# A change to a kernel

A Trainium2 kernel in raw Bass. Each change is traced through the code before it is run; then its result is given, and at the end why.

## The inputs

From the reference program:

~~~python
kernel_name = 'mk_vit_tower_d1_tok_img256_r4_34f72c'
~~~

The reference program's inputs, by name, type and shape:

~~~text
x: float32 [16, 1, 128, 512]
L0_tok_W: float32 [64, 64]
L0_tok_b: float32 [64]
L0_tok_pos_embed: float32 [1, 1024, 64]
L0_attn_Wk: float32 [64, 64]
L0_attn_bk: float32 [64]
L0_attn_Wq: float32 [64, 64]
L0_attn_bq: float32 [64]
L0_attn_Wv: float32 [64, 64]
L0_attn_bv: float32 [64]
L0_attn_Wr: float32 [64, 64]
L0_attn_br: float32 [64]
L0_ffn_gate_w: float32 [64, 16]
L0_ffn_gate_b: float32 [16]
L0_ffn_w1: float32 [16, 64, 128]
L0_ffn_w2: float32 [16, 64, 128]
L0_ffn_w3: float32 [16, 128, 64]
~~~

## The kernel

This version passes the check below. Parts that the changes do not touch are left out, as marked.

~~~python
from collections import namedtuple
from contextlib import ExitStack
import concourse.bass as bass
from concourse import mybir
F32 = mybir.dt.float32
F32R = mybir.dt.float32r
BF16 = mybir.dt.bfloat16
U32 = mybir.dt.uint32
ACT = mybir.ActivationFunctionType
ALU = mybir.AluOpType
AX_X = mybir.AxisListType.X
P = 128
IMAGES, MELS, FRAMES = 16, 128, 512
PATCH = 8
E = 64
TOKENS = (MELS // PATCH) * (FRAMES // PATCH)
HEAD = 8
HEADS2 = P // HEAD
EXPERTS, HIDDEN = 16, 128
EPS = 1e-5
PAIRS = IMAGES // 2
BLOCKS = TOKENS // P
COLS = 2 * BLOCKS
PIECE = 3
# ... lines 25 to 31 stand in the diff
GROUPS_ALL = START[PAIRS]
TILES = GROUP * max(GROUPS)
assert GROUP * min(GROUPS) * P >= 2 * 2 * TOKENS + (EXPERTS - 1) * (P - 1)
assert PIECES <= P and TILES >= (COLS * PIECES + EXPERTS * (TILE_PIECES - 1)) // TILE_PIECES
SLOTS = TILES * R
SPARE = -(-SLOTS // (PIECE * PIECES))
DRAM_PIECES = (SPARE + COLS) * PIECES
BOTH = 512
assert PIECE * PIECES <= BOTH and SLOTS * BOTH < 2 ** 23 and (SPARE + COLS) * PIECE < 256
ROUTE_RING = 3
MIXW = E + 1
ATT = ((0, 3), (3, 6), (6, 8))
BIG = 3.0e38
# ... lines 45 to 75 stand in the diff
ALONG = {4: ("att_ps_ready", 6), 8: ("k_ps_ready", 3), 12: ("logits_ps_ready", 2)}
APART = PAIRS - 2
SPAN = SUMS[-1][-1] + STORED + 1
def step_of(m, k):
    return BEGUN[m] + k - (AHEAD if m == 1 and k < 4 else 1 if m == 2 and k < 1 else 0)
# ... lines 81 to 86 left out
def nth(m):
    return sum(n < m for n in PIECED)
# ... lines 89 to 96 left out
def vit_kernel(nc, x, tok_w, tok_b, pos, wk, bk, wq, bq, wv, bv, wr, br, gate_w, gate_b, w1, w2, w3, out):
    xi_dram = nc.dram_tensor("xi_scratch", (2, 2, TOKENS, E), F32, kind="Internal").ap()
    pieces_dram = [nc.dram_tensor(f"rows_scratch{n}", (DRAM_PIECES, PIECE * 2 * E), F32, kind="Internal").ap() for n in range(3)]
    rows_dram = [d.rearrange("c (i e) -> (c i) e", i=PIECE)[0:SLOTS, :] for d in pieces_dram]
    y_dram = [nc.dram_tensor(f"y_scratch{n}", (SLOTS, E), F32, kind="Internal").ap() for n in range(3)]
    with ExitStack() as ctx:
        def sb(name, shape, dt=F32):
            return ctx.enter_context(nc.sbuf_tensor(name, shape, dt))
        def bank(name, width=512):
            return ctx.enter_context(nc.psum_tensor(name, [P, width], F32))
        def sem(name):
            return ctx.enter_context(nc.semaphore(name))
        ident = sb("ident", [P, P])
# ... lines 110 to 120 left out
        piece_id = sb("piece_id", [P, 1])
# ... lines 122 to 124 left out
        to_piece = sb("to_piece", [P, 2, 2, COLS, EXPERTS], BF16)
# ... lines 126 to 128 left out
        tiles_to_piece = sb("tiles_to_piece", [EXPERTS + 1, COLS, EXPERTS], BF16)
# ... lines 130 to 155 left out
        x_cols0 = sb("x_cols0", [P, PATCH, P])
        squares = sb("squares", [P, 2 * BLOCKS * E])
# ... lines 158 to 164 left out
        base0 = sb("base0", [P, BLOCKS, 2, E])
# ... lines 166 to 189 left out
        ssq2 = sb("ssq2", [P, COLS])
# ... lines 191 to 194 left out
        logits = sb("logits", [P, COLS, EXPERTS])
# ... lines 196 to 201 left out
        odds = sb("odds", [P, COLS])
# ... lines 203 to 206 left out
        tiles = sb("tiles", [EXPERTS, 1])
        tiles_all = sb("tiles_all", [EXPERTS + 1, P], BF16)
# ... lines 209 to 211 left out
        counted_all = sb("counted_all", [P, 2, P], BF16)
        ends = sb("ends", [EXPERTS, 1])
        past = sb("past", [EXPERTS, TILES])
        owner = [sb(f"owner{n}", [1, TILES], U32) for n in range(3)]
# ... lines 216 to 224 left out
        place_f = sb("place_f", [P, 2, COLS])
        both, slot_u = slots_u[:, 0].bitcast(U32), slots_u[:, 1].bitcast(U32)
# ... lines 227 to 233 stand in the diff
        rows_all = sb("rows_all", [P, 3, GROUP, 2, E])
        rows = [rows_all[:, n] for n in range(3)]
# ... lines 236 to 241 left out
        hid = [hid_all[:, n] for n in range(2)]
        hidT_all = sb("hidT_all", [P, 2, GROUP * P])
# ... lines 244 to 252 stand in the diff
        hx = (hx0[:, :], hid_all[:, :, :, :].rearrange("p n j h -> p (n j h)"))
        sums = sb("sums", [P, 4, TOKENS])
        w12_in = sums[:, :, :].rearrange("p a (e n h) -> p (a e) n h", n=2, h=HIDDEN)
        def rows_of(place):
            return place.rearrange("p (t b e) -> p t b e", b=2, e=E)
        y_of = [[rows_of(sums[:, r, :]), rows_of(place)] for r, place in enumerate((hx0[:, :], kexp[:, :]))]
# ... lines 259 to 263 left out
        turn_ps = bank("turn_ps")
        h_ps = bank("h_ps", 1024)
        hidT_ps = bank("hidT_ps")
        y_ps = bank("y_ps")
        wide_ps = bank("wide_ps", 1024)
        side_ps = bank("side_ps")
        wides, sides = (wide_ps, h_ps), (side_ps, hidT_ps)
        names = """const_ready tok_in_done tok_spread_done tok_turned tok_centered w_patch_done pos_loaded pos_done
# ... lines 272 to 282 left out
            piece_from_ready based route_gated gates_ps_ready gates_turned y_ps_summed
            rowsT_ps_ready rowsT_ready h_done tanh_done twice_done hid_done hidT_ps_ready hidT_ready y_done y_ready
            part_ready gated_ready result_ready""".split()
        S = {n: sem(n) for n in names}
        xi_stored = [sem(f"xi_stored{b}") for b in range(2)]
# ... lines 288 to 294 stand in the diff
        rows_zeroed = [sem(f"rows_zeroed{n}") for n in range(3)]
        block = ctx.enter_context(nc.Block())
# ... lines 297 to 304 left out
        def sums_at(s):
            for m in range(PAIRS):
                for q in range(QUARTERS):
                    if s == SUMS[m][q]:
                        yield m, q
# ... lines 310 to 316 stand in the diff
                eng.wait_ge(S[name], count)
        def wait_on(eng, signal, count):
            if count > 0:
                eng.wait_ge(signal, count)
# ... lines 321 to 324 left out
        def part_of(m, n):
            t0, t1 = ATT[n]
            wide, side = wides[second(m)], sides[second(m)]
            src = (wide[:, 0:512], wide[:, 512:1024], side[:, :])[n]
# ... lines 329 to 339 stand in the diff
        def x_half(m, b, par):
            return x[2 * m + b, 0].rearrange("(t i2) f -> t i2 f", i2=2 * PATCH)[:, par * PATCH:(par + 1) * PATCH, :]
        @block.sync
        def _(sp):
            def small(dst, src, signal="small_in"):
                sp.dma_start(dst, src).then_inc(S[signal], 16)
            def load_x(m):
                wait(sp, "x_turned", used(m))
# ... lines 348 to 437 left out
        def _(pool):
# ... lines 439 to 448 left out
            ready(gp.affine_select(out=ident[:, :], in_=ident[:, :], compare_op=ALU.not_equal, fill=1.0,
                                   base=0, pattern=[[-1, P]], channel_multiplier=1))
            hm = head_mask[:, :].rearrange("p (g j) -> p g j", j=HEAD)
            ready(gp.affine_select(out=hm, in_=hm, compare_op=ALU.is_ge, fill=0.0,
                                   base=0, pattern=[[-HEAD, HEADS2], [0, HEAD]], channel_multiplier=1))
            bm = block_mask[:, :]
            ready(gp.affine_select(out=image_mask[:, 0:1], in_=image_mask[:, 0:1], compare_op=ALU.is_ge, fill=0.0,
                                   base=E - 1, pattern=[[0, 1]], channel_multiplier=-1))
            ready(gp.affine_select(out=image_mask[:, 1:2], in_=image_mask[:, 1:2], compare_op=ALU.is_ge, fill=0.0,
                                   base=-E, pattern=[[0, 1]], channel_multiplier=1))
            pool.wait_ge(S["const_ready"], 9)
            ready(gp.affine_select(out=hm, in_=hm, compare_op=ALU.is_ge, fill=0.0,
                                   base=HEAD - 1, pattern=[[HEAD, HEADS2], [0, HEAD]], channel_multiplier=-1))
# ... lines 462 to 465 left out
            ready(gp.affine_select(out=before_f, in_=ones[:, :], compare_op=ALU.is_ge, fill=0.0,
                                   base=-1, pattern=[[1, P]], channel_multiplier=-1))
            ready(gp.affine_select(out=upto[:, :], in_=ones[0:EXPERTS, 0:EXPERTS], compare_op=ALU.is_ge, fill=0.0,
                                   base=0, pattern=[[1, EXPERTS]], channel_multiplier=-1))
            def sort_consts():
# ... lines 471 to 485 left out
                for n in range(2):
                    step(gp.affine_select(out=in_col[:, n], in_=in_col[:, n], compare_op=ALU.is_ge, fill=0.0,
                                          base=-n * P, pattern=[[EXPERTS, COLS], [1, EXPERTS]], channel_multiplier=-1))
                    step(gp.affine_select(out=at_col[:, n], in_=at_col[:, n], compare_op=ALU.not_equal, fill=1.0,
                                          base=n * P, pattern=[[-EXPERTS, COLS], [-1, EXPERTS]], channel_multiplier=1))
                step(gp.affine_select(out=tiles_f[0], in_=tiles_f[0], compare_op=ALU.is_ge, fill=0.0,
                                      base=-1, pattern=[[0, COLS], [1, EXPERTS]], channel_multiplier=-1))
                step(gp.affine_select(out=tiles_f[1], in_=tiles_f[1], compare_op=ALU.not_equal, fill=float(TILE_PIECES),
                                      base=0, pattern=[[0, COLS], [-1, EXPERTS]], channel_multiplier=1))
                pool.wait_ge(S["same_expert_ready"], 1)
                for n in range(2):
                    step(gp.affine_select(out=before_cols[:, n], in_=same_expert[:, :].unsqueeze(1).broadcast_to([P, COLS, EXPERTS]),
                                          compare_op=ALU.is_ge, fill=0.0,
                                          base=-1 - n * P, pattern=[[EXPERTS, COLS], [0, EXPERTS]], channel_multiplier=-1))
                stepped()
                last = EXPERTS - 1
# ... lines 502 to 509 left out
                step(gp.affine_select(out=tiles_f[1][:, :, last], in_=tiles_f[1][:, :, last], compare_op=ALU.is_ge, fill=-float(TILE_PIECES),
                                      base=-EXPERTS, pattern=[[0, COLS]], channel_multiplier=1))
# ... lines 512 to 514 left out
                step(gp.affine_select(out=tiles_f[1][:, :, last], in_=tiles_f[1][:, :, last], compare_op=ALU.not_equal, fill=0.0,
                                      base=-last, pattern=[[0, COLS]], channel_multiplier=1))
# ... lines 517 to 530 left out
            def scatter_place(m):
                if m >= 3:
                    wait(pool, "rowsT_ps_ready", START[m - 2])
                else:
# ... lines 535 to 545 stand in the diff
                    wait(pool, "place_ready", m + 1)
                    wait(pool, "z_split", m + 1)
# ... lines 548 to 554 left out
            def gather(m, j):
# ... lines 556 to 563 left out
                if j == 0 and apart(m):
                    wait(pool, "att_ps_ready", 3 * PAIRS)
# ... lines 566 to 568 left out
            def gather_pieces(m, j):
# ... lines 570 to 576 left out
                gp.indirect_dma_start(y_pieces[j][0:PIECES, :], None, y_dram[m % 3].rearrange("(c i) e -> c (i e)", i=PIECE),
                                      bass.IndirectOffsetOnAxis(ap=piece_from[0:PIECES, j:j + 1], axis=0)).then_inc(gathered[0][q], 16)
# ... lines 579 to 590 left out
            for s in range(SPAN):
                if 0 <= s - LAG < GROUPS_ALL:
                    wait(pool, "rowsT_ps_ready", min(s - LAG + 2, GROUPS_ALL))
                for half in (2 * s - 1, 2 * s):
                    for m, j in routes_at(half):
                        scatter_pieces(m, j)
# ... lines 597 to 603 stand in the diff
        @block.scalar
        def _(act):
            sc = nc.scalar
            def turn_x(m):
                wait_on(act, x_loaded[second(m)], 64 if m < 2 else 64 * m)
                wait(act, "mean_ps_ready", used(m))
                sc.activation(x_cols[second(m)].rearrange("p j (r f) -> p r f j", r=2),
                              x_in[second(m)].rearrange("p r (f j) -> p r f j", j=PATCH), ACT.Copy).then_inc(S["x_turned"], 1)
            def attend(m, k):
                plan, wide_ps = PLANS[m], wides[second(m)]
                if k == plan.kexp:
# ... lines 615 to 617 left out
                    sc.activation(kexp[:, :], wide_ps[:, :], ACT.Exp, bias=kshift[:, 0:1], accum_out=ksum[:, 0:1]).then_inc(S["k_exp"], 1)
                if k == plan.squares:
                    wait(act, "logits_ps_ready", used(m))
# ... lines 621 to 666 left out
            def turn(g):
# ... lines 668 to 670 left out
                sc.activation(rowsT[g % 2][:, 0:GROUP * w], turn_ps[:, 0:GROUP * w], ACT.Copy).then_inc(S["rowsT_ready"], 1)
# ... lines 672 to 681 left out
            def copy_hidT(g):
                wait(act, "hidT_ps_ready", g + 1)
                if g == 0:
                    act.wait_ge(S["h2_ready"], 3 * 2)
                wait(act, "y_done", g - 1)
                w = width(pair_of(g)[0])
                sc.activation(hidT[g % 2][:, 0:GROUP * w], hidT_ps[:, 0:GROUP * w], ACT.Copy).then_inc(S["hidT_ready"], 1)
            def copy_y(g):
                wait(act, "y_done", g + 1)
                wait_on(act, y_stored[g % 2], 16 * (g // 2))
# ... lines 692 to 709 stand in the diff
                before = summed_there(m)
                if before >= 0:
                    wait(act, "gated_ready", QUARTERS * before + q + 1)
                if n and q == 0:
                    for b in range(2):
                        act.wait_ge(xi_stored[b], 16 * PAIRS)
# ... lines 716 to 725 left out
            for s in range(SPAN):
# ... lines 727 to 730 left out
                    copy_y(g - 3)
                for m, k in steps_at(s):
# ... lines 733 to 744 stand in the diff
                    if step_of(m, 0) - 1 == s:
                        turn_x(m)
# ... lines 747 to 753 stand in the diff
            ve = nc.vector
            def setup_first():
# ... lines 756 to 761 left out
                ve.tensor_reduce(tok_mean[:, :], src, AX_X, ALU.add).then_inc(S["tok_centered"], 1)
# ... lines 763 to 786 left out
            def setup_rest():
                count = [0]
# ... lines 789 to 811 left out
                for d in range(2):
                    half = slice(d * E, (d + 1) * E)
# ... lines 814 to 857 left out
            def attend(m, k):
                plan, wide_ps, side_ps = PLANS[m], wides[second(m)], sides[second(m)]
# ... lines 860 to 925 left out
                        ve.tensor_tensor(h2[m % RING][:, blocks], src[:, :, :, 0:E], base[second(m)][:, blocks], ALU.add).then_inc(S["h2_ready"], 1)
# ... lines 927 to 946 left out
                if k == plan.count:
                    if m in PIECED:
                        count(m)
                    else:
# ... lines 951 to 956 stand in the diff
                    find_owners(m)
            def pick(m):
                wait(dve, "logits_ps_ready", m + 1)
                ve.tensor_tensor(logits[:, :, :], sides[second(m)][:, 0:COLS * EXPERTS].rearrange("p (j e) -> p j e", e=EXPERTS),
                                 gate_bias[:, :].unsqueeze(1).broadcast_to([P, COLS, EXPERTS]), ALU.add).then_inc(S["logits_ready"], 1)
                wait(dve, "logits_ready", m + 1)
                wait(dve, "weights_done", WEIGHTS)
                wait(dve, "place_summed", 2 * m)
                wait(dve, "moved_ready", nth(m))
                for r in range(2):
                    n = 10 * m + 5 * r
                    src = (logits, others)[r]
                    ve.tensor_reduce(top[r][:, :], src[:, :, :], AX_X, ALU.max).then_inc(S["picked"], 1)
# ... lines 970 to 1000 left out
            def count(m):
# ... lines 1002 to 1010 left out
                for n in range(2):
                    ve.tensor_scalar(counted_all[:, n, :], ones[:, :], counted[:, n:n + 1], None, ALU.mult).then_inc(S["counted_spread"], 1)
            def count_tiles(m):
                if m in PIECED:
                    wait(dve, "total_ps_ready", nth(m) + 1)
                else:
                    wait(dve, "rank_ps_ready", m - nth(m) + 1)
                wait(dve, "tiles_spread", m)
                each = TILE_PIECES if m in PIECED else P
                ve.tensor_scalar(filled[:, :], sides[second(m)][0:EXPERTS, 258:259], 1.0 / each, 0.5 - 0.5 / each,
                                 ALU.mult, ALU.add).then_inc(S["tiles_ready"], 1)
                wait(dve, "tiles_ready", 3 * m + 1)
                ve.tensor_scalar(rounded[:, :], filled[:, :], MAGIC, None, ALU.add).then_inc(S["tiles_ready"], 1)
                wait(dve, "tiles_ready", 3 * m + 2)
                ve.tensor_scalar(tiles[:, :], rounded[:, :], MAGIC, None, ALU.subtract).then_inc(S["tiles_ready"], 1)
                wait(dve, "tiles_ready", 3 * m + 3)
                wait(dve, "base_ps_ready", m)
                ve.tensor_scalar(tiles_all[0:EXPERTS, :], ones[0:EXPERTS, :], tiles[:, 0:1], None, ALU.mult).then_inc(S["tiles_spread"], 1)
            def find_past(m):
                ve.tensor_copy(ends[:, :], sides[second(m)][0:EXPERTS, 259:260]).then_inc(S["ends_ready"], 1)
# ... lines 1031 to 1043 stand in the diff
                    wait(dve, "ranked", 2 * m + r + 1)
                    wait(dve, "place_ready", m)
                    wait(dve, "both_ready", nth(m))
                    ve.tensor_reduce(place_f[:, r, :], placed[r][:, :, :], AX_X, ALU.add).then_inc(S["place_summed"], 1)
                wait(dve, "place_summed", 2 * m + 2)
# ... lines 1049 to 1052 left out
                if m in PIECED:
                    ve.tensor_scalar(place[m % RING][:, :, :], both[:, :, :], BOTH.bit_length() - 1, None,
                                     ALU.logical_shift_right).then_inc(S["place_ready"], 1)
                else:
# ... lines 1057 to 1079 stand in the diff
                    i = COLS * nth(m) + j
                    wait(dve, "slot_ready", nth(m) + 1)
                    wait(dve, "piece_ps_ready", i - ROUTE_RING + 1)
                    ve.tensor_scalar(route[i % ROUTE_RING][:, :, :], slot_id[:, :, :], slot[:, 0, j:j + 1], None,
                                     ALU.is_equal).then_inc(S["route_begun"], 1)
                for j in js:
                    i = COLS * nth(m) + j
                    wait(dve, "route_begun", i + 1)
                    ve.scalar_tensor_tensor(route[i % ROUTE_RING][:, :, :], slot_id[:, :, :], slot[:, 1, j:j + 1],
                                            route[i % ROUTE_RING][:, :, :].bitcast(F32), ALU.is_equal, ALU.add).then_inc(S["route_ready"], 1)
            def find_gates(j):
                n = (PAIRS - 1) % RING
                if j == 0:
                    wait(dve, "gates_ready", PAIRS)
                    h = h2[n][:, :, :, :].rearrange("p t b e -> p (t b) e")
                    wait(dve, "squared2", PAIRS)
                    ve.tensor_tensor(h, h, mean_all[n][:, :, :].rearrange("p t b -> p (t b)").unsqueeze(2).broadcast_to([P, COLS, E]),
                                     ALU.add).then_inc(S["based"], 1)
# ... lines 1098 to 1129 left out
            def sum_up(m, q):
# ... lines 1131 to 1140 left out
                ve.tensor_tensor(result[i][:, blocks], result[i][:, blocks], h2[n][:, blocks], ALU.add).then_inc(S["result_ready"], 1)
# ... lines 1142 to 1146 left out
            for s in range(SPAN):
# ... lines 1148 to 1156 left out
                for m, k in steps_at(s):
                    attend(m, k + 0.5)
# ... lines 1159 to 1165 stand in the diff
                if 0 <= s - GATES < COLS:
                    find_gates(s - GATES)
        @block.tensor
        def _(pe):
# ... lines 1170 to 1183 left out
            def embed(m, quarter):
                wide_ps = wides[second(m)]
# ... lines 1186 to 1190 left out
                for j in range(quarter * PATCH // 4, (quarter + 1) * PATCH // 4):
                    for b in range(2):
                        half = slice(b * E, (b + 1) * E)
# ... lines 1194 to 1217 left out
            def attend(m, k):
                plan, wide_ps, side_ps = PLANS[m], wides[second(m)], sides[second(m)]
# ... lines 1220 to 1258 left out
                if k == plan.logits:
                    wait(pe, "zT_ready", m + 1)
# ... lines 1261 to 1263 left out
                    mm.then_inc(S["logits_ps_ready"], 1)
                slots = side_ps[:, 0:COLS * EXPERTS]
                if k == plan.base and m in PIECED:
                    wait(pe, "counted_spread", 2 * nth(m) + 2)
                    wait(pe, "sort_consts_ready", 1)
                    wait(pe, "same_expert_ready", 2)
                    for n in range(2):
                        te.matmul(side_ps[0:EXPERTS, 258:259], same_expert_b[:, :], counted_all[:, n, 0:1], start=(n == 0), stop=(n == 1))
                    for n in range(2):
                        te.matmul(side_ps[0:PIECES, 312:328], counted_all[:, n, 0:PIECES], to_first[:, n, :], start=(n == 0), stop=(n == 1))
                    for n in range(2):
                        te.matmul(slots, before_b[:, n, :], hot_b[:, :, :].rearrange("p j e -> p (j e)"), start=(n == 0), stop=False)
# ... lines 1276 to 1290 stand in the diff
                    te.matmul(slots, tiles_all[0:EXPERTS, :], tiles_to_rows[:, :, :].rearrange("q j e -> q (j e)"), start=False, stop=True)
                    te.matmul(side_ps[0:EXPERTS, 259:260], upto[:, :], tiles[:, :], start=True, stop=True).then_inc(S["base_ps_ready"], 1)
                if k == plan.owner:
                    wait(pe, "past_ready", m + 1)
                    wait(pe, "ranked", 2 * m + 2)
                    te.matmul(side_ps[0:1, 260:260 + TILES], ones[0:EXPERTS, 0:1], past[:, :], start=True, stop=True).then_inc(S["owner_ps_ready"], 1)
# ... lines 1297 to 1319 left out
                if k == plan.rank and m not in PIECED:
                    wait(pe, "hot_sum_ready", m - nth(m) + 1)
# ... lines 1322 to 1327 left out
                if k == plan.zturn:
                    wait(pe, "z_ready", m + 1)
                    wait(pe, "mean_ready", 3 * m + 3)
                    for t in range(BLOCKS):
# ... lines 1332 to 1353 stand in the diff
                    wait(pe, "gates_turned", COLS)
                    wait(pe, "rowsT_ready", GROUPS_ALL)
                    wait(pe, "hidT_ready", GROUPS_ALL)
                    wait(pe, "hid_done", 2 * GROUPS_ALL)
                wait_on(pe, gathered[0][q], 16 * 2 * COLS // QUARTERS * (gathers(m) - 1) + 16 * COLS // QUARTERS)
# ... lines 1359 to 1371 stand in the diff
            def load_owners(g):
                m, i = pair_of(g)
                wait(pe, "owner_ready", m + 1)
                _, experts[g] = nc.values_load_multi_w_load_instructions(owner[m % 3][0:1, i * GROUP:(i + 1) * GROUP], engines=[te.engine],
                                                                         min_val=0, max_val=EXPERTS - 1,
                                                                         skip_runtime_bounds_check_because="a count of experts, held to EXPERTS - 1 by find_owners")
            def project_in(g):
                m, i = pair_of(g)
                w = width(m)
                if g == 0:
                    load_owners(0)
                    pe.wait_ge(S["experts_ready"], 4)
                    pe.wait_ge(S["zT_ready"], 2)
                wait(pe, "rowsT_ready", g + 1)
                for i, half in enumerate(HALVES):
                    wait(pe, "hid_done", 2 * g + i - 1)
                    for j in range(half.start, half.stop):
                        for w12, first in ((w_hi, True), (w_lo, False)):
                            mm = te.matmul(h_ps[0:w, j * 256:(j + 1) * 256], rowsT[g % 2][:, j * w:(j + 1) * w],
                                           w12[:, bass.ds(experts[g][j], 1), :, :].rearrange("d a n h -> d (a n h)"), start=first, stop=not first)
# ... lines 1392 to 1394 left out
            def turn_hidden(g):
# ... lines 1396 to 1401 stand in the diff
                    mm = te.transpose(hidT_ps[:, j * w:(j + 1) * w], hid[g % 2][0:w, j, :], ident[0:w, 0:w])
                mm.then_inc(S["hidT_ps_ready"], 1)
            def project_out(g):
                w = width(pair_of(g)[0])
                wait(pe, "hidT_ready", g + 1)
# ... lines 1407 to 1412 left out
            for s in range(SPAN):
                if s == XI_OUT:
                    setup_rest()
# ... lines 1416 to 1427 stand in the diff
                    project_out(g - 2)
# ... lines 1429 to 1441 stand in the diff
        "L0_ffn_w1", "L0_ffn_w2", "L0_ffn_w3"]
# ... lines 1443 to 1456 left out
~~~

## The check

Each version is built for the chip and then run in the instruction-level simulator with its race detector on. The run must end, and the outputs must be finite and agree with the reference within bounds. A version can fail by a data race, a semaphore race, a deadlock, NaN or inf, wrong values, a read of memory that it has not written, or a refusal by the build. The simulator fills memory that was never written with NaN and refuses most reads of bytes that still belong to an earlier tile. The race detector takes semaphore waits and drains, with what follows from them, as order. Queue order serves between TensorE's matmuls and transposes, except in the row-tile case below; on another engine it does not order a compute instruction's write after an earlier compute instruction's read, whatever the distance. It also counts as data races, when nothing orders them, two engines on one PSUM bank and 32-partition quadrant, reads included; two matmuls from different row tiles of one tiling mode into one bank and quadrant; and two Pool instructions in which different Q7 cores both read or both write the same 16 partitions, the cores being counted from each operand's start partition. A wait on an engine's compute instruction covers its earlier compute instructions. Most reads of SBUF or PSUM bytes last written under another tensor's name are refused, padding included.

## Change 1, to the kernel above

~~~diff
--- before.py
+++ after.py
@@ -25,7 +25,7 @@
 PIECES = (2 * P + EXPERTS * (PIECE - 1)) // PIECE
 TILE_PIECES = P // PIECE
 R = TILE_PIECES * PIECE
-PIECED = (7,)
+PIECED = (6, 7)
 GROUP = 4
 GROUPS = tuple(13 if m in PIECED else 12 for m in range(PAIRS))
 START = tuple(sum(GROUPS[:m]) for m in range(PAIRS + 1))
@@ -45,31 +45,32 @@
 ROOT = E ** -0.5
 MAGIC = float(2 ** 23)
 Plan = namedtuple("Plan", """embed squares normed bases mean means keys kmax kexp kturn queries values qexp qsum context scales mix
-    qturn mixed attend added squares2 ssq2 normed2 zturn zparts logits pick rank odds count base tiles bases2 ends owner""")
+    qturn mixed attend added squares2 ssq2 normed2 zturn zparts logits pick rank odds count base tiles bases2 moves ends owner""")
 FIRST = Plan(embed=(0.75, 1, 1.5, 2), squares=2.5, normed=2.5, bases=3.5, mean=5.5, means=5.5, keys=4.5, kmax=4.5, kexp=5, kturn=5,
              queries=(6, 6.5, 7, 7.5), values=(6.5, 6.5, 7.5, 7.5), qexp=7.5, qsum=8, context=8, scales=8.5, mix=8.5, qturn=9, mixed=9.5,
              attend=10, added=10.5, squares2=10.5, ssq2=11, normed2=11.5, zturn=12.5, zparts=12.5, logits=13, pick=13.5,
-             rank=15, odds=15, count=15, base=15.5, tiles=None, bases2=None, ends=15.5, owner=16)
+             rank=15, odds=15, count=15, base=15.5, tiles=None, bases2=None, moves=None, ends=15.5, owner=16)
 LATER = Plan(embed=(1, 1.5, 2, 2), squares=2.5, normed=2.5, bases=3.5, mean=6.5, means=6.5, keys=5, kmax=5.5, kexp=6, kturn=6,
              queries=(7, 7.5, 8, 8.5), values=(7.5, 7.5, 8.5, 8.5), qexp=8.5, qsum=9, context=9, scales=9.5, mix=10, qturn=10, mixed=10.5,
              attend=11, added=11.5, squares2=11.5, ssq2=12, normed2=12.5, zturn=13.5, zparts=13.5, logits=14, pick=14.5,
-             rank=16, odds=15.5, count=16.5, base=17, tiles=None, bases2=None, ends=17.5, owner=18)
+             rank=16, odds=15.5, count=16.5, base=17, tiles=None, bases2=None, moves=None, ends=17.5, owner=18)
 AT_ONCE = FIRST._replace(zturn=12, logits=12.5, pick=12.5, rank=13, count=13, odds=14.5, base=13.5, ends=13.5, owner=14)
 PLANS = (AT_ONCE._replace(mean=3.5), AT_ONCE._replace(mean=2.5), FIRST,
-         LATER, LATER, LATER, LATER, LATER._replace(tiles=17.5, bases2=18, ends=18.5, owner=19))
+         LATER, LATER, LATER, LATER._replace(tiles=17.5, bases2=18.75, moves=19, ends=19.5, owner=20),
+         LATER._replace(mean=8, means=8.5, tiles=17.5, bases2=18, moves=18.5, ends=18.5, owner=19))
 XI_OUT, HX_IN, X_NEXT = 2, 3, 4
 LAST_STEP = 20
 BEGUN = (0, 6, 13, 26, 39, 52, 65, 78)
 AHEAD = 4
 LAG = 23
-ROUTES = (None, None, None, None, None, None, None, 196)
-GATES = 105
+ROUTES = {6: (169, 1), 7: (196, 2)}
+GATES = 106
 SPREAD = (6, 7, 7, 6)
 EVEN, GROUPS_NEXT = 4, 13
-SCATTER = (16, 22, 28, 44, 59, 72, 85, None)
-GATHER = (38, 51, 65, 78, 91, 102, 111, 123)
-SUMS = ([[43 + 14 * m + q for q in range(4)] for m in range(5)]
-        + [[112, 113, 114, 115], [121, 122, 122, 123], [124, 125, 126, 127]])
+SCATTER = (16, 22, 28, 44, 59, 72, None, None)
+GATHER = (38, 51, 65, 78, 86, 98, 111, 124)
+SUMS = ([[43 + 14 * m + q for q in range(4)] for m in range(4)]
+        + [[94, 95, 96, 97], [107, 108, 109, 110], [122, 123, 123, 124], [125, 126, 127, 128]])
 STORED = 2
 QUARTERS = 4
 WARM = 6
@@ -227,7 +228,7 @@
         place = [sb(f"place{n}", [P, 2, COLS], U32) for n in range(RING)]
         slot, moved = slots_f[:, 0:2], slots_f[:, 2]
         moves = placed[0]
-        piece_at = sb("piece_at", [P, COLS], U32)
+        piece_at = [sb(f"piece_at{n}", [P, COLS], U32) for n in range(2)]
         piece_from = sb("piece_from", [P, COLS], U32)
         gated_route = [sb(f"gated_route{n}", [P, PIECE, PIECES]) for n in range(4)]
         route = [sb(f"route{n}", [P, PIECE, PIECES], F32R) for n in range(ROUTE_RING)]
@@ -244,9 +245,10 @@
         hidT = [hidT_all[:, n] for n in range(2)]
         one = PIECE * 2 * E
         flat = (w_patch[:, :, :, :].rearrange("p j t e -> p (j t e)"), x_in0[:, :, :].rearrange("p r f -> p (r f)"),
-                x_cols0[:, :, :].rearrange("p j c -> p (j c)"), squares[:, :])
-        pieces = [place[:, n * one:(n + 1) * one] for place, count in zip(flat, (10, 2, 2, 2)) for n in range(count)]
-        assert len(pieces) == COLS and one == PIECE * P
+                x_cols0[:, :, :].rearrange("p j c -> p (j c)"))
+        pieces = [[place[:, n * one:(n + 1) * one] for place, count in zip(flat + (last,), (10, 2, 2, 2)) for n in range(count)]
+                  for last in (base0[:, :, :, :].rearrange("p t b e -> p (t b e)"), squares[:, :])]
+        assert len(pieces[0]) == COLS and one == PIECE * P
         x_in = (x_in0[:, :, :], twice_y[:, :].rearrange("p (r f) -> p r f", r=2))
         x_cols = (x_cols0[:, :, :], rows_all[:, 0:2].rearrange("p n j a e -> p (n j a e)").rearrange("p (j c) -> p j c", c=P))
         base = (base0[:, :, :, :], hidT_all[:, :, :].rearrange("p n (t b e) -> p (n t) b e", b=2, e=E))
@@ -288,7 +290,7 @@
         x_loaded = [sem(f"x_loaded{n}") for n in range(2)]
         result_out = [sem(f"result_out{n}") for n in range(2)]
         scattered = [sem(f"scattered{n}") for n in range(3)]
-        pieces_out = sem("pieces_out")
+        pieces_out = [sem(f"pieces_out{n}") for n in range(len(PIECED))]
         rows_in = [sem(f"rows_in{n}") for n in range(3)]
         y_stored = [sem(f"y_stored{n}") for n in range(2)]
         gathered = [[sem(f"gathered{n}_{q}") for q in range(QUARTERS)] for n in range(2)]
@@ -310,7 +312,7 @@
         def routes_at(half):
             for m in PIECED:
                 for j in range(COLS):
-                    if ROUTES[m] + j // 2 == half:
+                    if ROUTES[m][0] + j // ROUTES[m][1] == half:
                         yield m, j
         def wait(eng, name, count):
             if count > 0:
@@ -329,11 +331,13 @@
             return slice(t0, t1), src[:, 0:(t1 - t0) * 2 * MIXW].rearrange("p (t b e) -> p t b e", b=2, e=MIXW)
         def wait_scattered(eng, m):
             if m in PIECED:
-                eng.wait_ge(pieces_out, 16 * COLS)
+                eng.wait_ge(pieces_out[nth(m)], 16 * COLS)
             else:
                 eng.wait_ge(scattered[m % 3], 16 * 2 * COLS * sum(n % 3 == m % 3 and n not in PIECED for n in range(m + 1)))
-        def piece_place(j):
-            return wide_ps[:, j % 2 * 512:(j % 2 + 1) * 512]
+        def in_between(m):
+            return m < PAIRS - 1
+        def piece_place(m, j):
+            return (turn_ps, hidT_ps)[j % 2][:, :] if in_between(m) else wide_ps[:, j % 2 * 512:(j % 2 + 1) * 512]
         def quarter_place(q):
             return (turn_ps[:, 0:COLS * E // QUARTERS], hidT_ps[:, 0:COLS * E // QUARTERS],
                     h_ps[:, 0:COLS * E // QUARTERS], h_ps[:, 512:512 + COLS * E // QUARTERS])[q]
@@ -535,11 +539,11 @@
                     pool.wait_ge(rows_zeroed[m % 3], 16)
             def scatter_pieces(m, j):
                 if j == 0:
-                    wait(pool, "piece_at_ready", 1)
+                    wait(pool, "piece_at_ready", nth(m) + 1)
                     scatter_place(m)
-                wait(pool, "piece_ready", j + 1)
-                gp.indirect_dma_start(pieces_dram[m % 3], bass.IndirectOffsetOnAxis(ap=piece_at[0:PIECES, j:j + 1], axis=0),
-                                      pieces[j][0:PIECES, :], None).then_inc(pieces_out, 16)
+                wait(pool, "piece_ready", COLS * nth(m) + j + 1)
+                gp.indirect_dma_start(pieces_dram[m % 3], bass.IndirectOffsetOnAxis(ap=piece_at[nth(m)][0:PIECES, j:j + 1], axis=0),
+                                      pieces[nth(m)][j][0:PIECES, :], None).then_inc(pieces_out[nth(m)], 16)
             def scatter(m, j):
                 n = m % 3
                 if j == 0:
@@ -597,7 +601,7 @@
                 for m, j in scatters_at(s):
                     scatter(m, j)
                 for m, j in gathers_at(s):
-                    if m in PIECED:
+                    if m == PAIRS - 1:
                         gather_pieces(m, j)
                     else:
                         gather(m, j)
@@ -692,18 +696,23 @@
                 w = width(pair_of(g)[0])
                 sc.activation(y[g % 2][0:w].rearrange("p j e -> p (j e)"), y_ps[0:w, 0:GROUP * E], ACT.Copy).then_inc(S["y_ready"], 1)
             def take_piece(m, j):
-                wait(act, "piece_ps_ready", j + 1)
-                if j == 0:
+                wait(act, "piece_ps_ready", COLS * nth(m) + j + 1)
+                if j == 0 and nth(m) == 0:
                     wait(act, "emb_ps_ready", 2 * PAIRS)
+                    wait(act, "x_turned", PAIRS)
                     wait(act, "mean_ps_ready", PAIRS)
-                    wait(act, "x_turned", PAIRS)
+                    wait(act, "h2_ready", 3 * (PAIRS - 1))
+                elif j == 0:
+                    wait_scattered(act, PIECED[0])
                     wait(act, "logits_ps_ready", PAIRS)
-                sc.activation(pieces[j][0:PIECES, :], piece_place(j)[0:PIECES, 0:PIECE * 2 * E], ACT.Copy).then_inc(S["piece_ready"], 1)
+                if in_between(m) and j == COLS - 2:
+                    wait(act, "h2_ready", 3 * PAIRS)
+                sc.activation(pieces[nth(m)][j][0:PIECES, :], piece_place(m, j)[0:PIECES, 0:PIECE * 2 * E], ACT.Copy).then_inc(S["piece_ready"], 1)
             def take_gates(j):
                 wait(act, "gates_ps_ready", j + 1)
                 if j == 0:
                     wait_scattered(act, PAIRS - 1)
-                sc.activation(pieces[j][0:PIECES, :], piece_place(j)[0:PIECES, 0:PIECE * P], ACT.Copy).then_inc(S["gates_turned"], 1)
+                sc.activation(pieces[1][j][0:PIECES, :], piece_place(PAIRS - 1, j)[0:PIECES, 0:PIECE * P], ACT.Copy).then_inc(S["gates_turned"], 1)
             def weigh(m, q):
                 n = apart(m)
                 wait_on(act, gathered[n][q], 16 * 2 * COLS // QUARTERS * gathers(m))
@@ -733,12 +742,12 @@
                     attend(m, k)
                 if 0 <= g < GROUPS_ALL:
                     activate(g)
+                for m, j in routes_at(2 * s - 1):
+                    take_piece(m, j)
                 if 0 <= g - 1 < GROUPS_ALL:
                     copy_hidT(g - 1)
                 if 0 <= s - GATES - 2 < COLS:
                     take_gates(s - GATES - 2)
-                for m, j in routes_at(2 * s - 1):
-                    take_piece(m, j)
                 for m, k in steps_at(s):
                     attend(m, k + 0.5)
                 for m in range(1, PAIRS):
@@ -747,7 +756,7 @@
                 for m, j in routes_at(2 * s):
                     take_piece(m, j)
                 for m, q in sums_at(s):
-                    if m not in PIECED:
+                    if m < PAIRS - 1:
                         weigh(m, q)
         @block.vector
         def _(dve):
@@ -951,6 +960,8 @@
                         count_tiles(m)
                 if k == plan.tiles:
                     count_tiles(m)
+                if k == plan.moves:
+                    find_moves(m)
                 if k == plan.ends:
                     find_places(m)
                 if k == plan.owner + 0.5:
@@ -1031,13 +1042,25 @@
                 wait(dve, "ends_ready", m + 1)
                 wait(dve, "owner_ps_ready", m)
                 ve.tensor_scalar(past[:, :], tile_id[:, :], ends[:, 0:1], None, ALU.is_ge).then_inc(S["past_ready"], 1)
+            def find_moves(m):
+                i = nth(m)
+                wait(dve, "base_ps_ready", m + 1)
+                wait(dve, "place_summed", 2 * m)
+                wait(dve, "moved_ready", i)
+                lbs = piece_place(m, 1)[0:PIECES, :].rearrange("p (n j e) -> p n j e", n=2, e=EXPERTS)
+                ve.tensor_scalar(moves[0:PIECES], lbs[:, 0], piece_id[0:PIECES, 0:1], None, ALU.is_le).then_inc(S["moves_ready"], 1)
+                wait(dve, "moves_ready", 2 * i + 1)
+                ve.tensor_tensor(moves[0:PIECES], moves[0:PIECES], lbs[:, 1], ALU.mult).then_inc(S["moves_ready"], 1)
+                wait(dve, "moves_ready", 2 * i + 2)
+                wait(dve, "piece_at_ready", i)
+                ve.tensor_reduce(moved[0:PIECES, :], moves[0:PIECES], AX_X, ALU.add).then_inc(S["moved_ready"], 1)
             def find_places(m):
                 wait(dve, "base_ps_ready", m + 1)
                 slots = sides[second(m)][:, 0:COLS * EXPERTS].rearrange("p (j e) -> p j e", e=EXPERTS)
                 if m not in PIECED:
                     find_past(m)
                 wait(dve, "place_summed", 2 * m)
-                wait(dve, "moved_ready", nth(m))
+                wait(dve, "moved_ready", nth(m) + (m in PIECED))
                 for r in range(2):
                     ve.tensor_tensor(placed[r][:, :, :], hot[r][:, :, :], slots, ALU.mult).then_inc(S["ranked"], 1)
                 for r in range(2):
@@ -1057,23 +1080,20 @@
                     ve.tensor_copy(place[m % RING][:, :, :], place_f[:, :, :]).then_inc(S["place_ready"], 1)
             def find_pieces(m):
                 i, side_ps = nth(m), sides[second(m)]
+                wait(dve, "slot_u_ready", i)
                 wait(dve, "place_ready", m)
                 ve.tensor_copy(both[:, :, :], place_f[:, :, :]).then_inc(S["both_ready"], 1)
                 wait(dve, "both_ready", i + 1)
+                wait(dve, "slot_ready", i)
                 ve.tensor_scalar(slot_u[:, :, :], both[:, :, :], BOTH - 1, None, ALU.bitwise_and).then_inc(S["slot_u_ready"], 1)
                 wait(dve, "slot_u_ready", i + 1)
+                wait(dve, "route_ready", COLS * i)
                 ve.tensor_copy(slot[:, :, :], slot_u[:, :, :]).then_inc(S["slot_ready"], 1)
-                lbs = piece_place(1)[0:PIECES, :].rearrange("p (n j e) -> p n j e", n=2, e=EXPERTS)
-                ve.tensor_scalar(moves[0:PIECES], lbs[:, 0], piece_id[0:PIECES, 0:1], None, ALU.is_le).then_inc(S["moves_ready"], 1)
-                wait(dve, "moves_ready", 2 * i + 1)
-                ve.tensor_tensor(moves[0:PIECES], moves[0:PIECES], lbs[:, 1], ALU.mult).then_inc(S["moves_ready"], 1)
-                wait(dve, "moves_ready", 2 * i + 2)
-                ve.tensor_reduce(moved[0:PIECES, :], moves[0:PIECES], AX_X, ALU.add).then_inc(S["moved_ready"], 1)
-                wait(dve, "moved_ready", i + 1)
-                ve.scalar_tensor_tensor(piece_at[0:PIECES, :], moved[0:PIECES, :], piece_id[0:PIECES, 0:1], side_ps[0:PIECES, 312:328],
+                ve.scalar_tensor_tensor(piece_at[i][0:PIECES, :], moved[0:PIECES, :], piece_id[0:PIECES, 0:1], side_ps[0:PIECES, 312:328],
                                         ALU.add, ALU.add).then_inc(S["piece_at_ready"], 1)
-                wait(dve, "piece_at_ready", 1)
-                ve.tensor_scalar(piece_from[0:PIECES, :], piece_at[0:PIECES, :], float(SLOTS // PIECE - 1), None, ALU.min).then_inc(S["piece_from_ready"], 1)
+                if m == PAIRS - 1:
+                    wait(dve, "piece_at_ready", i + 1)
+                    ve.tensor_scalar(piece_from[0:PIECES, :], piece_at[i][0:PIECES, :], float(SLOTS // PIECE - 1), None, ALU.min).then_inc(S["piece_from_ready"], 1)
                 find_past(m)
             def find_routes(m, js):
                 for j in js:
@@ -1159,7 +1179,7 @@
                 for m, js in routes_of(2 * s + 1):
                     find_routes(m, js)
                 for m, q in sums_at(s):
-                    if m in PIECED:
+                    if m == PAIRS - 1:
                         sum_up_pieces(m, q)
                     else:
                         sum_up(m, q)
@@ -1276,15 +1296,19 @@
                     for n in range(2):
                         mm = te.matmul(slots, counted_all[:, n, :], to_slot[:, n, :, :].rearrange("p j e -> p (j e)"), start=False, stop=False)
                     mm.then_inc(S["total_ps_ready"], 1)
-                    wait(pe, "zT_ready", m + 1)
+                if k == plan.bases2:
+                    starts = piece_place(m, 1)
+                    if in_between(m):
+                        wait(pe, "hidT_ready", step_of(m, 18) - LAG)
+                    else:
+                        wait(pe, "zT_ready", m + 1)
+                    wait(pe, "tiles_spread", m + 1)
                     for n in range(2):
-                        te.matmul(piece_place(1)[0:PIECES, :], counted_all[:, n, 0:PIECES], to_piece[:, n, :, :, :].rearrange("p a j e -> p (a j e)"),
+                        te.matmul(starts[0:PIECES, :], counted_all[:, n, 0:PIECES], to_piece[:, n, :, :, :].rearrange("p a j e -> p (a j e)"),
                                   start=(n == 0), stop=False)
-                if k == plan.bases2:
-                    wait(pe, "tiles_spread", m + 1)
+                    te.matmul(starts[0:PIECES, 256:512], tiles_all[:, 0:PIECES], tiles_to_piece[:, :, :].rearrange("q j e -> q (j e)"),
+                              start=False, stop=True)
                     te.matmul(slots, tiles_all[0:EXPERTS, :], tiles_to_slot[0:EXPERTS, :, :].rearrange("q j e -> q (j e)"), start=False, stop=True)
-                    te.matmul(piece_place(1)[0:PIECES, 256:512], tiles_all[:, 0:PIECES], tiles_to_piece[:, :, :].rearrange("q j e -> q (j e)"),
-                              start=False, stop=True)
                     te.matmul(side_ps[0:EXPERTS, 259:260], upto[:, :], tiles[:, :], start=True, stop=True).then_inc(S["base_ps_ready"], 1)
                 if k == plan.base and m not in PIECED:
                     wait(pe, "tiles_spread", m + 1)
@@ -1332,22 +1356,29 @@
                         mm = te.transpose(wide_ps[:, t * P:(t + 1) * P], z[:, t, :, :].rearrange("p b e -> p (b e)"), ident[:, :])
                     mm.then_inc(S["zT_ps_ready"], 1)
             experts = {}
-            def move_rows(m, j):
+            def move_rows(m, j, g):
+                i = COLS * nth(m) + j
                 if j == 0:
                     wait(pe, "z_split", m + 1)
-                    wait(pe, "piece_at_ready", 1)
-                wait(pe, "route_ready", j + 1)
-                wait(pe, "piece_ready", j - 1)
+                    wait(pe, "piece_at_ready", nth(m) + 1)
+                if in_between(m):
+                    wait(pe, *(("rowsT_ready", g + 2), ("hidT_ready", g))[j % 2])
+                wait(pe, "route_ready", i + 1)
+                wait(pe, "piece_ready", i - 1)
                 for n in range(PIECE):
-                    mm = te.matmul(piece_place(j)[0:PIECES, n * 2 * E:(n + 1) * 2 * E], route[j % ROUTE_RING][:, n, :],
+                    mm = te.matmul(piece_place(m, j)[0:PIECES, n * 2 * E:(n + 1) * 2 * E], route[i % ROUTE_RING][:, n, :],
                                    z_parts[m % 2][:, j // 2, j % 2, :, :].rearrange("p n e -> p (n e)"), start=True, stop=True)
                 mm.then_inc(S["piece_ps_ready"], 1)
+            def wait_pieces(half):
+                for m, j in routes_at(half):
+                    if in_between(m):
+                        wait(pe, "piece_ready", COLS * nth(m) + j + 1)
             def turn_gates(j):
                 wait(pe, "route_gated", 3 * j + 3)
-                wait(pe, "piece_ready", COLS)
+                wait(pe, "piece_ready", COLS * len(PIECED))
                 wait(pe, "gates_turned", j - 1)
                 for n in range(PIECE):
-                    mm = te.transpose(piece_place(j)[0:PIECES, n * P:(n + 1) * P], gated_route[j % 3][:, n, :], ident[:, :])
+                    mm = te.transpose(piece_place(PAIRS - 1, j)[0:PIECES, n * P:(n + 1) * P], gated_route[j % 3][:, n, :], ident[:, :])
                 mm.then_inc(S["gates_ps_ready"], 1)
             def sum_pieces(m, q):
                 if q == 0:
@@ -1359,13 +1390,14 @@
                 for i in range(COLS // QUARTERS):
                     j = q * COLS // QUARTERS + i
                     for n in range(PIECE):
-                        mm = te.matmul(quarter_place(q)[:, i * E:(i + 1) * E], pieces[j][0:PIECES, n * P:(n + 1) * P],
+                        mm = te.matmul(quarter_place(q)[:, i * E:(i + 1) * E], pieces[1][j][0:PIECES, n * P:(n + 1) * P],
                                        y_pieces[j][0:PIECES, n * E:(n + 1) * E], start=(n == 0), stop=(n == PIECE - 1))
                 mm.then_inc(S["y_ps_summed"], 1)
             def turn(g):
                 w = width(pair_of(g)[0])
                 wait_on(pe, rows_in[g % 3], 16 * (g // 3 + 1))
                 wait(pe, "rowsT_ready", g)
+                wait_pieces(2 * (g - 2 + LAG) - 1)
                 for j in range(GROUP):
                     mm = te.transpose(turn_ps[:, j * w:(j + 1) * w], rows[g % 3][0:w, j, :, :].rearrange("p n e -> p (n e)"), ident[0:w, 0:w])
                 mm.then_inc(S["rowsT_ps_ready"], 1)
@@ -1396,6 +1428,9 @@
                 w = width(pair_of(g)[0])
                 wait(pe, "hid_done", 2 * g + 2)
                 wait(pe, "hidT_ready", g)
+                wait_pieces(2 * (g + LAG))
+                if g + LAG == step_of(PIECED[0], 18):
+                    wait(pe, "moves_ready", 2)
                 if g == 0:
                     pe.wait_ge(S["owner_ready"], 2)
                 for j in range(GROUP):
@@ -1416,12 +1451,12 @@
                 g = s - LAG
                 if 0 <= g < GROUPS_ALL:
                     project_in(g)
+                for m, j in routes_at(2 * s - 1):
+                    move_rows(m, j, g)
                 if 0 <= g - 1 < GROUPS_ALL:
                     turn_hidden(g - 1)
                 for m, k in steps_at(s):
                     attend(m, k)
-                for m, j in routes_at(2 * s - 1):
-                    move_rows(m, j)
                 if 0 <= g + 2 < GROUPS_ALL:
                     turn(g + 2)
                 if 0 <= g - 2 < GROUPS_ALL:
@@ -1429,13 +1464,13 @@
                 for m, k in steps_at(s):
                     attend(m, k + 0.5)
                 for m, j in routes_at(2 * s):
-                    move_rows(m, j)
+                    move_rows(m, j, g)
                 for m, k in steps_at(s):
                     attend(m, k + 0.75)
                 if 0 <= s - GATES - 1 < COLS:
                     turn_gates(s - GATES - 1)
                 for m, q in sums_at(s):
-                    if m in PIECED:
+                    if m == PAIRS - 1:
                         sum_pieces(m, q)
 _INS = ["x", "L0_tok_W", "L0_tok_b", "L0_tok_pos_embed", "L0_attn_Wk", "L0_attn_bk", "L0_attn_Wq", "L0_attn_bq",
         "L0_attn_Wv", "L0_attn_bv", "L0_attn_Wr", "L0_attn_br", "L0_ffn_gate_w", "L0_ffn_gate_b",
~~~

### Trace

1. The diff, hunk by hunk.
- `PIECED = (6, 7)`: GROUPS becomes 12 for m=0..5 and 13 for m=6,7, so GROUPS_ALL = 98.
- Plans gain `moves`. Pair 6 gets `tiles=17.5, bases2=18.75, moves=19, ends=19.5, owner=20`. Pair 7 gets `mean=8, means=8.5`, where LATER has 6.5 for both.
- `ROUTES = {6: (169, 1), 7: (196, 2)}`, and GATES, SCATTER, GATHER and SUMS are retimed.
- `piece_at` becomes two tensors. `pieces` becomes two lists: pair 6 ends in base0, pair 7 in squares.
- `pieces_out` becomes one semaphore per pieced pair, and `wait_scattered` indexes it.
- `piece_place(m, j)`: pair 6 uses the turn_ps and hidT_ps banks, pair 7 uses wide_ps.
- Pool: scatter_pieces counts per pair, and gather_pieces runs for pair 7 only.
- ACT: take_piece gets new waits and a new position in the step.
- DVE: find_moves is split out of find_pieces, with waits for reuse.
- PE: the starts matmuls move to bases2. move_rows takes g and moves in the step. `wait_pieces` is added in turn and turn_hidden.

2. Sizes. TOKENS = 16*64 = 1024, BLOCKS = 8, COLS = 16. base0 holds 8*2*64 = 1024 floats, and two pieces of 3*2*64 = 384 take 768. The lists hold 10+2+2+2 = 16 entries. SBUF grows by one [P,16] U32, or 64 bytes per partition. No space question arises.

3. Pair 6 moves, with BEGUN[6]=65. bases2=18.75 falls in step 83 and moves=19 in step 84. PE in bases2 waits `"hidT_ready", step_of(m, 18) - LAG` = 83-23 = 60. That covers groups 0..59, and step 83 has issued turn_hidden(59), so hidT_ps has been read by ACT. find_moves then reads hidT_ps at step 84. turn_hidden(60), also at step 84, tests `g + LAG == step_of(PIECED[0], 18)`, 83 == 83, and waits `moves_ready` 2. The second increment is the last PSUM read, since the third instruction reads only SBUF `moves`. DVE needs only base_ps_ready 7, issued at step 83.75, so no cycle shows here.

4. Routes of pair 6. Half 169+j is 2s-1 or 2s. j=0 is half 169, so s=85. j=1 is half 170, s=85. j=14 is half 183, s=92. DVE makes route 0 in `routes_of(2 * s + 1)` at s=84 (169 = 2*84+1), after find_places at 19.5 in the same step. The route and piece_at waits can therefore be met before step 85.

5. PSUM sharing at s=85. PE runs project_in(62), then `move_rows(6, 0, 62)`, which writes turn_ps after `rowsT_ready` 64. That is groups 0..63, and turn(63) was issued at step 84. Then come turn_hidden(61), attend(m, k) and turn(64). Inside turn(64), `wait_pieces(2 * (g - 2 + LAG) - 1)` is half 2*(62+23)-1 = 169, so PE waits `piece_ready` >= COLS*0+0+1 = 1. The bank is protected, but PE stops until ACT has taken piece 0.

6. What does ACT need for piece 0? At s=85 it calls take_piece(6, 0) after activate(62). The first wait, piece_ps_ready 1, is met by move_rows. With `j == 0 and nth(m) == 0` it then waits:
- emb_ps_ready 16: pair 7 embeds at offsets 1 to 2, steps 79 to 80, which are past.
- x_turned 8: turn_x(7) is issued at step_of(7,0)-1 = 77, also past.
- mean_ps_ready 8: one increment per pair, so this is pair 7's.
- h2_ready 21: pair 6's base adds, at offset 11.5, step 76.

7. When does PE issue pair 7's mean? BEGUN[7] = 78, and step_of has no shift for m=7. The new plan puts mean at offset 8, which is step 86. With LATER's 6.5 it would have been step 84, before the routes begin. The matmul that increments mean_ps_ready stands in lines left out. Its name, the count PAIRS and turn_x's wait `"mean_ps_ready", used(m)` before x_cols is overwritten all tie it to the plan's `mean` on PE. If it were tied to `means`, 8.5 is step 86 as well.

8. Can the order be escaped? PE's program is in order: turn(64) at s=85 stands before everything of s=86. turn(64) is called, since `0 <= g + 2 < GROUPS_ALL` is 64 < 98. PE thus waits for piece_ready 1. ACT waits for mean_ps_ready 8 before the activation that increments piece_ready. No other printed instruction increments piece_ready. Even without turn's wait, at s=86 move_rows(6, 2) comes ahead of attend(7, 8) and waits `piece_ready` i-1 = 1. Two separate waits thus close the same ring. The TensorE reordering that the Trainium skill describes pulls only weight loads forward and keeps matmuls in program order, so it does not help.

9. Did the earlier version have this ring? There routes began at half 196, step 98, far past pair 7's mean at step 84, and the same wait was harmless. Here the wait for mean_ps_ready 8 moved to step 85 while the mean moved to step 86.

10. Remaining places, briefly.
- Pieces 14 and 15 of pair 6 lie in base0. `if in_between(m) and j == COLS - 2` waits h2_ready 24, which comes from pair 7's add at offset 11.5, step 89. Piece 14 is taken at step 92, so that closes.
- Pair 7's take_piece waits `wait_scattered(act, PIECED[0])`, 256 on pieces_out[0], before overwriting w_patch. It closes.
- find_pieces for i=1 waits slot_u_ready 1, slot_ready 1 and route_ready 16 before rewriting both, slot_u and slot, so reuse is ordered.
- turn_gates waits piece_ready 32, which is all of both pairs.

11. Weighing. No printed access unordered before step 85 was found. The ring at step 85 does not depend on timing: PE in turn(64) needs piece_ready 1, ACT in take_piece(6, 0) needs mean_ps_ready 8, and PE would issue that only at step 86. The forecast is a deadlock on every schedule; the one reservation is that the incrementing matmul itself is in unprinted lines.

Verdict before the run: it deadlocks (chance of passing: 9 in 100).

### Result

The version deadlocked.

~~~text
DeadlockException: Deadlock detected!
simulate(): machine quiescent with 14 timeline(s) still parked — deadlock:
  Core 0: PE waits for ACT, ACT waits for PE.
  Core 0: PE is stuck at I-14652 (Matmult, kernel.py:1402): piece_ready (Sem197) is 0 and must be >= 1. ACT I-3753 (Activation, kernel.py:710) would add 1, but comes 1 instruction after I-3752, where ACT is stuck; 31 more instructions would add to it.
  Core 0: ACT is stuck at I-3752 (EventSemaphore, just before kernel.py:710): mean_ps_ready (Sem117) is 7 and must be >= 8. PE I-14774 (Matmult, kernel.py:1326) would add 1, but comes 58 instructions after I-14652, where PE is stuck.
  Core 0: DVE is stuck at I-6715 (TensorReduce, kernel.py:902): qv_ps_ready (Sem133) is 29 and must be >= 30. PE I-14689 (Matmult, kernel.py:1232) would add 1, but comes 15 instructions after I-14652, where PE is stuck; 2 more instructions would add to it.
  Core 0: SP is stuck at I-489 (DMACopy, kernel.py:374): rowsT_ps_ready (Sem204) is 64 and must be >= 65. PE I-14655 (Matmult, kernel
~~~

## Trying a fix

Steps 5 to 8 found it: PE's piece_ready 0 of 1 is turn(64)'s wait_pieces; ACT's mean_ps_ready 7 of 8 is take_piece(6, 0)'s wait, with the mean 58 PE instructions behind. That wait likely guards only x_cols0, places 12 and 13, so it belongs at j == COLS - 4.

~~~diff
--- before.py
+++ after.py
@@ -701,9 +701,10 @@
                     wait(act, "emb_ps_ready", 2 * PAIRS)
                     wait(act, "x_turned", PAIRS)
-                    wait(act, "mean_ps_ready", PAIRS)
                     wait(act, "h2_ready", 3 * (PAIRS - 1))
                 elif j == 0:
                     wait_scattered(act, PIECED[0])
                     wait(act, "logits_ps_ready", PAIRS)
+                if in_between(m) and j == COLS - 4:
+                    wait(act, "mean_ps_ready", PAIRS)
                 if in_between(m) and j == COLS - 2:
                     wait(act, "h2_ready", 3 * PAIRS)
~~~

Piece 12 is half 181, step 91, five steps after PE issues pair 7's mean, so ACT can release piece 0 at step 85 and the ring opens. x_cols0 stays guarded. The risk is that the left-out mean matmul also reads w_patch, overwritten from step 85, which would race; load_x waiting for x_turned suggests x_in0 is not read. Later steps, where pair 6's pieces meet turn(72) and the sums, are untested and may hide another fault. Chance of passing: 66 in 100.

The patched version passed the check.

The run confirms that the ring is gone and that no race, wrong value or further deadlock shows; the patched version was not run on a chip. The patch cures the fault: each overwrite of x_cols0 still waits for pair 7's mean, and no part of the change is given up. That the wait guards only x_cols0 was a guess at left-out lines, which the clean run bears out. No other printed place needs mending.

## Why change 1 failed

A semaphore wait cannot be met when the in-order queue that would supply the increment is itself waiting for something the waiter gives later. That follows from program order on PE and ACT, whatever the timing.

In the passing kernel the same wait was safe: routes began at step 98, and pair 7's mean (offset 6.5) came at step 84.

A chip would hang as well: the Trainium skill's debugging page names an unsatisfiable set of semaphore waits as a cause of hangs (not run).

The trace in hindsight. The forecast was right, and steps 5 to 8 decided it. The two waits that step 8 names do close the ring, and at least two more on PE do so as well: move_rows(6, 1), late in step 85, waits hidT_ready 62, which ACT's copy_hidT(61) gives only after take_piece(6, 0), and turn_hidden(62) at step 86 also stands before attend(7, 8) and calls `wait_pieces(2 * (g + LAG))` = half 170, needing piece_ready 2. Step 7 rested on left-out lines for the mean matmul; the message, with a PE Matmult as the missing increment, settles that doubt. Step 4 used `routes_of`, also left out; move_rows running far enough for turn(64) to be reached agrees with it. Step 10 expected the remaining waits to close, and the patched version ran to its end.

To carry over. When work is moved earlier, or a stage that it waits for later, recompute the step of each wait kept from the old schedule, and check that the in-order queue supplying it does not wait, ahead of that increment, for something that the waiter gives only after its wait.
